# A change to a kernel

A Trainium2 kernel in raw Bass. Each change is traced through the code before it is run; then its result is given, and at the end why.

## The inputs

From the reference program:

~~~python
kernel_name = 'mk_gnn_preln_d4_gnn_r32_743ca8'
~~~

The reference program's inputs, by name, type and shape:

~~~text
x: float32 [625, 512]
src: int32 [20000]
dst: int32 [20000]
edge_type_10: int32 [20000]
edge_weight: float32 [20000]
node_vec1: float32 [625, 1]
L0_gnn_W1: float32 [512, 512]
L0_gnn_b1: float32 [512]
L0_gnn_W2: float32 [512, 512]
L0_gnn_b2: float32 [512]
L1_gnn_W1: float32 [512, 64]
L1_gnn_b1: float32 [64]
L1_gnn_W2: float32 [64, 512]
L1_gnn_b2: float32 [512]
L2_gnn_f_w1: float32 [64, 16]
L2_gnn_f_b1: float32 [16]
L2_gnn_f_w2: float32 [16, 16]
L2_gnn_f_b2: float32 [16]
L2_gnn_s1_w: float32 [4, 16, 512]
L2_gnn_s1_b: float32 [4, 512]
L2_gnn_b1_w: float32 [4, 16, 512]
L2_gnn_b1_b: float32 [4, 512]
L2_gnn_wq: float32 [4, 512, 512]
L2_gnn_bq: float32 [4, 512]
L2_gnn_wk: float32 [4, 512, 512]
L2_gnn_bk: float32 [4, 512]
L2_gnn_wv: float32 [4, 512, 512]
L2_gnn_bv: float32 [4, 512]
L2_gnn_wo: float32 [4, 512, 512]
L2_gnn_bo: float32 [4, 512]
L2_gnn_s2_w: float32 [4, 16, 512]
L2_gnn_s2_b: float32 [4, 512]
L2_gnn_b2_w: float32 [4, 16, 512]
L2_gnn_b2_b: float32 [4, 512]
L2_gnn_m_w1: float32 [4, 512, 512]
L2_gnn_m_b1: float32 [4, 512]
L2_gnn_m_w2: float32 [4, 512, 512]
L2_gnn_m_b2: float32 [4, 512]
L3_gnn_Wq: float32 [2, 512, 512]
L3_gnn_bq: float32 [2, 512]
L3_gnn_Wk: float32 [2, 512, 512]
L3_gnn_bk: float32 [2, 512]
L3_gnn_Wv: float32 [2, 512, 512]
L3_gnn_bv: float32 [2, 512]
L3_gnn_Ws: float32 [2, 512, 512]
L3_gnn_bs: float32 [2, 512]
L3_gnn_W1: float32 [512, 1024]
L3_gnn_b1: float32 [1024]
L3_gnn_W2: float32 [1024, 512]
L3_gnn_b2: float32 [512]
L3_gnn_ln_g: float32 [512]
L3_gnn_ln_b: float32 [512]
~~~

## The kernel

This version passes the check below. Parts that the changes do not touch are left out, as marked.

~~~python
from contextlib import ExitStack
import concourse.bass as bass
import numpy as np
from concourse import mybir
FP32, F32R = mybir.dt.float32, mybir.dt.float32r
BF16, FP16, I32 = mybir.dt.bfloat16, mybir.dt.float16, mybir.dt.int32
ALU = mybir.AluOpType
ACT = mybir.ActivationFunctionType
N, D, E = 625, 512, 20000
TILES, R = 5, 125
C = D // 128
H2 = 314
W = 2 * H2
SLOTS = 4
PASSES = ((0, 0), (0, 1), (1, 0))
NOEDGE = -1.0e30
EPS = 1e-5
BLOCKS, HEADS2 = 4, 4
LAYERS, HEADS3 = 2, 8
SCALE2, SCALE3 = float(np.sqrt(D // HEADS2)), float(np.sqrt(D // HEADS3))
HID = 64
RING_P = 5
SMALL_RING = 8
COND = 16
ET = E // R
# ... lines 26 to 32 stand in the diff
        self.at, self.uses = {}, [0] * SLOTS
        for i, n in enumerate(names):
            if n != "-":
                assert n not in self.at, n
                self.at[n] = (i % SLOTS, self.uses[i % SLOTS])
                self.uses[i % SLOTS] += 1
        self.before = list(counts)
        counts[:] = [b + times * n for b, n in zip(counts, self.uses)]
    def count(self, name, it):
        s, k = self.at[name]
        return it * self.uses[s] + (self.before[s] + k)
# ... lines 44 to 55 left out
    def __init__(self, sem, per_body=0):
        self.sem, self.per_body, self.n, self.it = sem, per_body, 0, 0
# ... lines 58 to 60 left out
    def done(self, ins):
        ins.then_inc(self.sem, 1)
        self.n += 1
# ... lines 64 to 99 left out
spo0 scale:s0_0 ws2 scale:s0_1 spo1 scale:s0_2 spo2 scale:s0_3 scale:s0_4 row1:0 scale:s1_0 row1:1 scale:s1_1
row1:2 row1:3 scale:s1_2 scale:s1_3 row1:4 scale:s1_4 scale:s2_0 scale:s2_1 scale:s2_2 scale:s2_3 spp0
scale:s2_4 spf0 spp1 scale:s3_0 scale:s3_1 scale:s3_2 scale:s3_3 scale:s3_4 spo3 rstd:n2_0 spf1 spp2 rstd:n2_1
# ... lines 103 to 137 left out
spw0 spw1 scale:s0_0 scale:s0_1 spw2 scale:s0_2 spw3 scale:s0_3 scale:s0_4 scale:s1_0 scale:s1_1 scale:s1_2
scale:s1_3 scale:s1_4 scale:s2_0 scale:s2_1 scale:s2_2 scale:s2_3 scale:s2_4 scale:s3_0 scale:s3_1 scale:s3_2
scale:s3_3 scale:s3_4 scale:s4_0 scale:s4_1 scale:s4_2 scale:s4_3 scale:s4_4 spq0 spq1 scale:s5_0 scale:s5_1
scale:s5_2 scale:s5_3 spk0 spk1 scale:s5_4 scale:s6_0 spv0 spv1 scale:s6_1 scale:s6_2 scale:s6_3 scale:s6_4
scale:s7_0 scale:s7_1 scale:s7_2 scale:s7_3 scale:s7_4 spv2 spv3 spq2 spq3 spk2 spk3
# ... lines 143 to 149 left out
def build(nc, a, out):
    sizes = dict(res=10240, mask=12576, w0=16384, w1=16384, w2=16384, yt=20480, qk=20096, v=20480,
                 p=12576, pt=25120, ot=20096, ws=8192, cond=2528, rows=6144, small=4096)
# ... lines 153 to 157 left out
    def sb(name, region, shape, dtype=FP32, skip=0):
        return nc.alloc_sbuf_tensor_at(name, shape, dtype, offset=at[region] + skip, align_bytes=16)
# ... lines 160 to 169 left out
    def wide(s, p0=0, p1=128):
        return ps[s][p0:p1, :].rearrange("p (a b) -> p a b", a=2)[:, :, 0:H2]
# ... lines 172 to 180 left out
    ident = small("ident", [128, 128])
# ... lines 182 to 201 left out
    vtmp = sb("vtmp", "ot", [R, 2, D])
# ... lines 203 to 209 left out
    pt = pair("pt", "pt", [R, TILES, W])
    ot = pair("ot", "ot", [128, C, W])
# ... lines 212 to 215 left out
    def sem(name):
        return nc.alloc_semaphore(name)
# ... lines 218 to 222 left out
    def matmul3(pe, out_ap, lhs, rhs, count, ready=None):
        for kk in range(count):
# ... lines 225 to 228 left out
            for n, (i, j) in enumerate(PASSES):
# ... lines 230 to 232 left out
    def pe_wide(pe, jobs, name, it, lhs, rhs, count, m=128, ready=None, parts=(0, 1)):
        s = jobs.acquire(pe, name, it) if 0 in parts else jobs.at[name][0]
        for half in parts:
            ins = matmul3(pe, ps[s][0:m, 512 * half:512 * half + H2], lhs,
                          lambda j, kk: rhs(j, kk)[:, H2 * half:H2 * half + H2], count, None if half else ready)
# ... lines 238 to 242 left out
    def pe_transposes(pe, jobs, name, it, source, count, rows_in, rows_out):
        s = jobs.acquire(pe, name, it)
        for b in range(count):
            ins = pe.transpose(ps[s][0:rows_out, 128 * b:128 * b + rows_in], source(b),
                               ident[0:rows_in, 0:rows_in])
        ins.then_inc(jobs.filled[s], 1)
    def t_slice(t):
        return slice(t * R, (t + 1) * R)
    def proj(weights, act):
        return (lambda c: (lambda i, kk: weights[i][:, kk, c * 128:(c + 1) * 128])), (lambda j, kk: act[j][:, kk, :])
    def split_weights(pool, steps, slot, split_sem, pieces=range(C), cols=D):
        for kk in pieces:
            own(pool)
            steps.done(pool.tensor_scalar(w[slot][0][:, kk, 0:cols], w_raw[slot][:, kk, 0:cols], 1.0, 1.0,
                                          ALU.mult, ALU.mult))
# ... lines 258 to 265 left out
    def pool_rstd(pool, steps, t, rstd_done):
        own(pool)
        steps.done(pool.tensor_scalar(rstd[:, t:t + 1], mv[:, t, 1:2], EPS, 1.0, ALU.add, ALU.mult))
# ... lines 269 to 272 left out
        pool.tensor_scalar(nmr[:, t:t + 1], mv[:, t, 0:1], rstd[:, t:t + 1], -1.0, ALU.mult,
                           ALU.mult).then_inc(rstd_done, 1)
    def act_hi(act, jobs, name, it, out_ap, in_ap, hi_done, bias=0.0):
        jobs.wait_filled(act, name, it)
        act.activation(out_ap, in_ap, ACT.Identity, bias=bias).then_inc(hi_done, 1)
    def pe_scores(pe, jobs, h, t, it, qs, ks, r0, r1):
        pe_wide(pe, jobs, f"s{h}_{t}", it, lambda i, kk: qs[i][r0:r1, t_slice(t)], lambda j, kk: ks[j][r0:r1, :], 1, R)
# ... lines 280 to 283 left out
    def pe_values(pe, jobs, h, c, it, parts=(0, 1), order=()):
        for part in parts:
# ... lines 286 to 289 left out
            pe_wide(pe, jobs, f"pv{h}", it, lambda i, kk: v[i][:, kk, c * 128:(c + 1) * 128],
                    lambda j, kk: pt[j][:, kk, :], TILES, parts=(part,))
    def dve_scores(dve, jobs, u, it, scale):
# ... lines 293 to 296 left out
        dve.tensor_tensor_reduce(out=halves(prob[:, u % RING_P, :]), in0=wide(s, 0, R),
                                 in1=halves(mask[:, u % TILES, :]), scale=-scale, scalar=1e20, op0=ALU.add,
                                 op1=ALU.min, accum_out=low[:, o:o + 1]).then_inc(jobs.drained[s], 1)
    def act_exp(act, jobs, u, it, exp_done):
        jobs.wait_drained(act, f"s{u // TILES}_{u % TILES}", it)
        o = u % SMALL_RING
        act.activation(prob[:, u % RING_P, :], prob[:, u % RING_P, :], ACT.Exp, bias=low[:, o:o + 1], scale=-1.0,
                       accum_out=denom[:, o:o + 1]).then_inc(exp_done, 1)
    def dve_inverse(dve, steps, u, it, units, exp_done, rinv_done):
        dve.wait_ge(exp_done, it * units + u + 1)
        o = u % SMALL_RING
        steps.done(dve.tensor_scalar(rinv[:, o:o + 1], denom[:, o:o + 1], 1e-16, None, ALU.add))
        steps.wait(dve)
        dve.reciprocal(rinv[:, o:o + 1], rinv[:, o:o + 1]).then_inc(rinv_done, 1)
    def pool_inverse(pool, steps, u, ready):
# ... lines 312 to 314 left out
        steps.done(pool.tensor_scalar(rinv[:, o:o + 1], denom[:, o:o + 1], 1e-16, 1.0, ALU.add, ALU.mult))
        steps.wait(pool)
        steps.done(pool.tensor_tensor(rinv[:, o:o + 1], rinv[:, o:o + 1], neg_one[:, :], ALU.pow))
    def pool_scale(pool, u, it, units, rinv_done, scaled, count=None):
# ... lines 319 to 321 left out
        pool.tensor_scalar(prob[:, u % RING_P, :], prob[:, u % RING_P, :], rinv[:, o:o + 1], 1.0, ALU.mult,
                           ALU.mult).then_inc(scaled, 1)
    def pt_view(part, t):
        return pt[part][:, :, t_slice(t)]
    cnt = sb("cnt", "p", [R, TILES, W])
    cnt_i = cnt[:].bitcast(I32)
    ids = [sb(n, "rows", [R, ET], I32, skip) for n, skip in (("dst_i", 0), ("src_i", 640))]
    dstf = sb("dstf", "rows", [R, ET], FP32, 1280)
    srcf = sb("srcf", "rows", [R, ET], FP32, 1920)
    srcm = sb("srcm", "rows", [R, ET], FP32, 2560)
    srcv = sb("srcv", "rows", [R, ET], FP32, 3200)
    upper = sb("upper", "rows", [R, ET], FP32, 3840)
    node = sb("node", "qk", [R, W], FP16)
    OH = 8
# ... lines 336 to 348 stand in the diff
    s_ids, s_x, s_node, s_idf = sem("ids_loaded"), sem("x_loaded"), sem("node_made"), sem("ids_ready")
# ... lines 350 to 356 stand in the diff
    s_st, s_rs, s_hn, s_hh, s_hl = sem("a_stats"), sem("a_rstd"), sem("a_norm"), sem("a_hhi"), sem("a_hlo")
    s_pa, s_va = sem("a_pool_steps"), sem("a_dve_steps")
    s_ws0 = [sem(f"l0_w{n}_split") for n in range(3)]
    def column(dst, src):
        return dst, src
    with nc.Block() as block:
        @block.sync
        def _(sp):
            sp.dma_start(ids[0][:], a["dst"].rearrange("(p t) -> p t", t=ET)).then_inc(s_ids, 16)
            sp.dma_start(ids[1][:], a["src"].rearrange("(p t) -> p t", t=ET)).then_inc(s_ids, 16)
            sp.dma_start(x[:], a["x"].rearrange("(t p) f -> p t f", p=R)).then_inc(s_x, 16)
            sp.wait_ge(s_x, 16)
            for n, name in enumerate(("L0_gnn_W1", "L0_gnn_W2")):
                sp.dma_start(w_raw[n][:], a[name].rearrange("(c p) n -> p c n", p=128)).then_inc(s_wl[n], 16)
            with nc.allow_non_contiguous_dma("bias columns"):
# ... lines 372 to 374 left out
                    src = a[name] if pat == 1 else a[name].rearrange("b n -> (b n)")
                    sp.dma_start(dst[:], src.rearrange("(c p) -> p c", p=128)).then_inc(s_small, 16)
            sp.wait_ge(s_small, 8 * 16)
        @block.gpsimd
        def _(pool):
            steps = Steps(s_pa)
            pool.iota(node[:], [[1, W]], base=0, channel_multiplier=0,
                      allow_small_or_imprecise_dtypes=True).then_inc(s_node, 1)
            steps.done(pool.memset(ident[:], 0.0))
            steps.done(pool.memset(cnt[:], 0.0))
            steps.wait(pool)
# ... lines 386 to 405 stand in the diff
                pool.wait_ge(s_st, t + 1)
                pool_rstd(pool, steps, t, s_rs)
            for c in range(CHUNKS):
                add(c)
                if c < 2:
                    pool.wait_ge(s_wl[c], 16)
                    split_weights(pool, steps, c, s_ws0[c])
        @block.vector
        def _(dve):
            steps = Steps(s_va)
# ... lines 416 to 419 left out
            steps.done(dve.tensor_scalar(upper[:], srcf[:], float(H2), None, ALU.is_ge))
            steps.wait(dve)
            dve.tensor_scalar(srcv[:], upper[:], PACK - 1, 1.0, ALU.mult, ALU.add).then_inc(s_idf, 1)
            dve.scalar_tensor_tensor(out=srcm[:], in0=upper[:], scalar=-float(H2), in1=srcf[:], op0=ALU.mult,
                                     op1=ALU.add).then_inc(s_idf, 1)
            dve.wait_ge(s_idf, 3)
            dve.tensor_scalar(nsrcm[:], srcm[:], -1.0, None, ALU.mult).then_inc(s_idf, 1)
            dve.tensor_scalar(nsrcv[:], srcv[:], -1.0, None, ALU.mult).then_inc(s_idf, 1)
            dve.wait_ge(s_node, 1)
            def onehots(tile, o, first):
                if not first:
                    dve.wait_ge(s_ohu, tile - OH + 1)
                dve.tensor_scalar(oh_d[:, o, :], node[:], dstf[:, bass.ds(tile, 1)], None,
                                  ALU.is_equal).then_inc(s_oh, 1)
                if o not in OHA:
                    dve.tensor_scalar(oh_s[:, o, :], node[:, 0:H2], srcm[:, bass.ds(tile, 1)],
# ... lines 436 to 448 stand in the diff
                for o in range(OH):
                    onehots(c * CT + OH + o, o, False)
                    if c == 0 and o >= OH - TILES:
                        if o == OH - TILES:
                            dve.wait_ge(s_x, 16)
                        dve_stats(dve, steps, o + TILES - OH, x[:, o + TILES - OH, :], s_st)
                    if c > 0 and o < TILES:
                        unpack(c - 1, o)
                with dve.Fori(2, CT // OH) as j:
                    for o in range(OH):
                        onehots(j * OH + (c * CT + o), o, False)
                if c == 1:
                    for t in range(TILES):
                        dve.wait_ge(s_hh, t + 1)
                        dve.tensor_tensor(h_pair[1][:, t, :], res[:, t, :], h_pair[0][:, t, :].bitcast(FP32),
                                          ALU.subtract).then_inc(s_hl, 1)
            for m in range(TILES + 1):
                if m < TILES:
# ... lines 467 to 473 stand in the diff
            act.wait_ge(s_idf, 5)
            act.wait_ge(s_node, 1)
            def move(c):
                for m in range(TILES):
# ... lines 478 to 485 stand in the diff
                    if not first:
                        act.wait_ge(s_oha, nth - len(OHA) + 1)
                    act.activation(away[:, n, :], node[:, 0:H2], ACT.Abs,
                                   bias=nsrcm[:, bass.ds(tile, 1)]).then_inc(s_away, 1)
                    act.wait_ge(s_away, nth + 1)
                    if not first:
                        act.wait_ge(s_ohu, tile - OH + 1)
                    act.activation(oh_s[:, o, :], away[:, n, :], ACT.Relu, bias=srcv[:, bass.ds(tile, 1)],
                                   scale=nsrcv[:, bass.ds(tile, 1)]).then_inc(s_oha, 1)
            for c in range(CHUNKS):
                onehots(c, 0, c == 0)
                if c > 0:
                    move(c - 1)
                onehots(c, 1)
                if c == 0:
                    onehots(c, 2)
                    for t in range(TILES):
                        act.wait_ge(s_rs, t + 1)
                        act.activation(res[:, t, :], x[:, t, :], ACT.Relu, bias=nmr[:, t:t + 1],
                                       scale=rstd[:, t:t + 1]).then_inc(s_hn, 1)
                        act.wait_ge(s_hn, t + 1)
                        act.activation(h_pair[0][:, t, :], res[:, t, :], ACT.Copy).then_inc(s_hh, 1)
                    onehots(c, 3)
                else:
                    with act.Fori(2, CT // OH) as j:
                        onehots(c, j)
            move(CHUNKS - 1)
            for m in range(TILES):
                act.wait_ge(s_last, m + 1)
                act.activation(cnt[:, m, H2:W], cnt_i[:, m, H2:W], ACT.Copy).then_inc(s_float, 1)
        @block.tensor
        def _(pe):
            before = [sum(1 if p in OHA else 2 for p in range(o + 1)) for o in range(OH)]
            by_act = [sum(p in OHA for p in range(o + 1)) for o in range(OH)]
            GROUPS = CT // OH
            def ready(c, j, o):
                pe.wait_ge(s_oh, j * before[-1] + (c * GROUPS * before[-1] + before[o]))
                if by_act[o]:
                    pe.wait_ge(s_oha, j * by_act[-1] + (c * GROUPS * by_act[-1] + by_act[o]))
            def count(c, o, m, start=False, stop=False):
                return pe.matmul(bank((c * TILES + m) % 8), oh_d[:, o, t_slice(m)], oh_s[:, o, :], start=start, stop=stop)
            def edge_tile(c, j, o, stop=False):
                ready(c, j, o)
                for m in range(TILES):
                    ins = count(c, o, m, stop=stop)
                ins.then_inc(s_ohu, 1)
            for c in range(CHUNKS):
                FREE = range(3) if c else range(TILES)
                for o in range(2):
                    ready(c, 0, o)
# ... lines 536 to 542 stand in the diff
                ins.then_inc(s_ohu, 2)
                for o in range(2, OH):
                    edge_tile(c, 0, o)
                with pe.Fori(1, GROUPS - 1) as j:
                    for o in range(OH):
                        edge_tile(c, j, o)
                if c < CHUNKS - 1:
                    for o in range(OH):
                        edge_tile(c, GROUPS - 1, o, o == OH - 1)
                    pe.wait_ge(s_ohu, (c + 1) * CT)
                    pe.sem_inc(s_cf, TILES)
                else:
                    for m in range(TILES):
# ... lines 556 to 559 left out
                        ins.then_inc(s_cf, 1)
    bi = pair("bi", "pt", [R, TILES, W])
    ai_hi = sb("ai_hi", "ot", [R, TILES, W], F32R)
    ai_lo = sb("ai_lo", "ot", [R, 3, W], F32R, TILES * W * 4)
# ... lines 564 to 571 left out
    r_sum = sb("r_sum", "pt", [R, TILES, HID], FP32, 8 * W * 4)
# ... lines 573 to 581 left out
    noise = sb("noise", "pt", [64, W])
    phase = sb("phase", "pt", [64, W], FP32, W * 4)
    turns = sb("turns", "pt", [64, W], I32, 2 * W * 4)
    angle = sb("angle", "pt", [64, W], FP32, 3 * W * 4)
    emb = sb("emb", "pt", [64, W], FP32, 4 * W * 4)
    pre = sb("pre", "pt", [COND, W], FP32, 5 * W * 4)
    sig = sb("sig", "pt", [COND, W], FP32, 6 * W * 4)
    CONST = 8 * W * 4 + TILES * HID * 4
    act1 = sb("act1", "pt", [32, W], FP32, CONST)
    f_w1 = sb("f_w1", "pt", [64, COND], FP32, CONST + W * 4)
    f_w2 = sb("f_w2", "pt", [COND + 1, 128], FP32, CONST + W * 4 + 64)
    f_b1 = sb("f_b1", "pt", [COND, 1], FP32, CONST + W * 4 + 592)
    freq = sb("freq", "pt", [64, 1], FP32, CONST + W * 4 + 624)
    quarter = sb("quarter", "pt", [64, 1], FP32, CONST + W * 4 + 656)
    shift = sb("shift", "pt", [64, 1], FP32, CONST + W * 4 + 688)
# ... lines 597 to 621 left out
    def load_ws(sp, which, it):
        for quad in range(4):
            for n, kind in enumerate("sb"):
                sp.dma_start(ws_raw[32 * quad:32 * quad + COND, n, :],
                             block_of(f"L2_gnn_{kind}{which}_w", it).rearrange("a c n -> (a c) n")).then_inc(s_wsl, 16)
                sp.dma_start(ws_raw[32 * quad + COND:32 * quad + COND + 1, n, :],
                             block_of(f"L2_gnn_{kind}{which}_b", it)).then_inc(s_wsl, 16)
    WS_DMAS = 16
    def split_ws(pool, steps):
        own(pool)
        steps.done(pool.tensor_scalar(ws[:], ws_raw[:], 1.0, 1.0, ALU.mult, ALU.mult))
# ... lines 633 to 638 left out
    with nc.Block() as block:
        @block.sync
        def _(sp):
# ... lines 642 to 669 left out
            sp.dma_start(mask_spill, cnt[:]).then_inc(s_sp, 16)
# ... lines 671 to 677 left out
        def _(pool):
# ... lines 679 to 686 left out
            for t in range(TILES):
                steps.done(pool.tensor_scalar(ai(0, t), cnt[:, t, :], 1.0, 1.0, ALU.mult, ALU.mult))
                steps.wait(pool)
                pool.tensor_tensor(ai(1, t), cnt[:, t, :], ai(0, t).bitcast(FP32),
                                   ALU.subtract).then_inc(s_ai, 1)
            pool.wait_ge(s_row, 16)
            for t in range(TILES):
                pool.tensor_tensor(x[:, t, :], x[:, t, :], b2row[:], ALU.add).then_inc(s_xb, 1)
            pool.wait_ge(s_wl[2], 48)
            steps.done(pool.tensor_scalar(w_l1[1][:, 0:W2COL + D], w_l1[0][:, 0:W2COL + D], 1.0, 1.0, ALU.mult,
                                          ALU.mult))
# ... lines 698 to 715 left out
            pool.tensor_scalar(freq[:], freq[:], float(np.float32(2 * np.pi / 16)), 1.0, ALU.mult,
                               ALU.mult).then_inc(s_k, 1)
# ... lines 718 to 736 left out
            for part in pt:
# ... lines 738 to 740 left out
        def _(act):
# ... lines 742 to 745 left out
            for t in range(TILES):
                s = jobs.wait_filled(act, f"b{t}")
                act.activation(mask[:, t, 0:N].rearrange("p (a b) -> p a b", a=TILES), blocks(s, TILES, R),
                               ACT.Copy).then_inc(s_hn, 1)
                act.activation(bi[0][:, t, 0:N].rearrange("p (a b) -> p a b", a=TILES), blocks(s, TILES, R),
                               ACT.Copy).then_inc(s_hi, 1)
# ... lines 752 to 756 left out
            for c in range(C):
# ... lines 758 to 760 left out
                act.activation(halves(rtmp[:, c % 2, :]), wide(s), ACT.Relu,
                               bias=b0c[:, c:c + 1]).then_inc(jobs.drained[s], 1)
# ... lines 763 to 767 left out
            act.activation(halves(pre[:]), wide(s, 0, COND), ACT.Identity, bias=f_b1[:, 0:1]).then_inc(jobs.drained[s], 1)
            jobs.wait_drained(act, "c1")
            act.activation(sig[:], pre[:], ACT.Exp, scale=-1.0).then_inc(s_ex, 1)
            for t in range(TILES + 1):
                if t < TILES:
                    act.wait_ge(s_rs, t + 1)
                    act.activation(res[:, t, :], x[:, t, :], ACT.Relu, bias=nmr[:, t:t + 1],
                                   scale=rstd[:, t:t + 1]).then_inc(s_hn, 1)
                if t > 0:
                    s = jobs.at[f"y{t - 1}"][0]
                    act_hi(act, jobs, f"y{t - 1}", 0, ht1[0][:, :, t_slice(t - 1)], blocks(s, C), s_hi)
# ... lines 779 to 781 left out
            act.activation(halves(cond[:]), wide(s), ACT.Copy).then_inc(s_c2, 1)
            for t in range(TILES):
                act.wait_ge(s_rs, TILES + t + 1)
                act.activation(res[:, t, :], x[:, t, :], ACT.Relu, bias=nmr[:, t:t + 1],
                               scale=rstd[:, t:t + 1]).then_inc(s_hn, 1)
        @block.vector
        def _(dve):
# ... lines 789 to 796 left out
            def make_mask(n):
                counts, over, t = (mask, SCALE2, n) if n < TILES else (cnt, SCALE3, n - TILES)
# ... lines 799 to 802 left out
                diagonal = counts[:, t, t_slice(t)]
                steps.done(dve.tensor_tensor(diagonal, diagonal, ident[0:R, 0:R], ALU.subtract))
# ... lines 805 to 809 left out
                steps.done(dve.tensor_scalar(counts[:, t, :], counts[:, t, :], 0.0, NOEDGE, ALU.is_equal, ALU.mult))
                steps.wait(dve)
                dve.wait_ge(s_ln, n + 1)
                dve.scalar_tensor_tensor(out=counts[:, t, :], in0=scratch[:], scalar=over, in1=counts[:, t, :],
                                         op0=ALU.mult, op1=ALU.add).then_inc(s_m, 1)
            def embed_noise():
                dve.wait_ge(s_in, 48)
                dve.wait_ge(s_k, 4)
                steps.done(dve.tensor_scalar(phase[:], noise[:], freq[:, 0:1], None, ALU.mult))
                steps.wait(dve)
                steps.done(dve.tensor_scalar(turns[:], phase[:], float(1 / (2 * np.pi)), quarter[:, 0:1], ALU.mult,
                                             ALU.add))
                steps.wait(dve)
                steps.done(dve.scalar_tensor_tensor(out=angle[:], in0=turns[:], scalar=-TWO_PI_HIGH, in1=phase[:],
                                                    op0=ALU.mult, op1=ALU.add))
                steps.wait(dve)
                steps.done(dve.scalar_tensor_tensor(out=phase[:], in0=turns[:], scalar=-TWO_PI_LOW, in1=angle[:],
                                                    op0=ALU.mult, op1=ALU.add))
                steps.wait(dve)
                steps.done(dve.tensor_scalar(angle[:], phase[:], shift[:, 0:1], 3.14159, ALU.add, ALU.min))
                steps.wait(dve)
                dve.tensor_scalar(phase[:], angle[:], -3.14159, None, ALU.max).then_inc(s_ang, 1)
            def act_one():
                dve.wait_ge(s_ex, 1)
                steps.done(dve.tensor_scalar(sig[:], sig[:], 1.0, None, ALU.add))
# ... lines 835 to 837 left out
                dve.tensor_tensor(act1[0:COND, :], pre[:], sig[:], ALU.mult).then_inc(s_a1, 1)
# ... lines 839 to 856 left out
            def residual(name, t):
                s = jobs.wait_filled(dve, name)
                dve.tensor_tensor(x[:, t, :], ps[s][0:R, 0:D], x[:, t, :], ALU.add).then_inc(jobs.drained[s], 1)
            def lo_y(t):
                lo(f"y{t}", ht1[1][:, :, t_slice(t)], lambda s: blocks(s, C), ht1[0][:, :, t_slice(t)])
# ... lines 862 to 872 left out
            dve.tensor_tensor(r_sum[:], ps[s][0:R, 0:TILES * HID].rearrange("p (a b) -> p a b", a=TILES),
                              b1row[:].rearrange("p (a b) -> p a b", a=1).to_broadcast([R, TILES, HID]),
                              ALU.add).then_inc(jobs.drained[s], 1)
# ... lines 876 to 897 left out
        def _(pe):
            for t in range(TILES):
                pe_transposes(pe, jobs, f"b{t}", 0, lambda b: cnt[:, b, t_slice(t)], TILES, R, R)
# ... lines 901 to 908 left out
            def condition(name):
                s = jobs.acquire(pe, name)
                for half in range(2):
                    cols = slice(half * H2, half * H2 + H2)
                    if name == "c1":
                        ins = pe.matmul(ps[s][0:COND, 512 * half:512 * half + H2], f_w1[:], emb[:, cols], start=True,
                                        stop=True)
                    else:
                        ins = pe.matmul(ps[s][:, 512 * half:512 * half + H2], f_w2[:], act1[0:COND + 1, cols],
                                        start=True, stop=True)
                ins.then_inc(jobs.filled[s], 1)
            def r_tile(t):
                jobs.wait_drained(pe, f"y{t}")
                return matmul3(pe, ps[r_slot][0:R, t * HID:(t + 1) * HID], lambda i, kk: ht1[i][:, kk, t_slice(t)],
                               lambda j, kk: w_l1[1 + j][:, kk * HID:(kk + 1) * HID], C)
            for name in tail[:-2]:
                t = int(name[1]) if name != "r" else 0
                if name[0] == "o":
                    pe_natural(pe, jobs, name, 0, lambda i, kk: ft[i][:, kk, t_slice(t)],
# ... lines 928 to 949 left out
            for t in range(TILES):
                pe_natural(pe, jobs, f"p{t}", 0, lambda i, kk: gt[i][:, t_slice(t)],
# ... lines 952 to 961 left out
    enc = sb("enc", "ot", [128, C, W])
    acc = sb("acc", "ot", [128, C, W], FP32, C * W * 4)
# ... lines 964 to 983 left out
    qd = [[sb(f"q_{p}{n}_doubled", "qk", [128, W], F32R, (2 * n + i) * W * 4) for i, p in enumerate("eo")] for n in range(2)]
    kd = [[sb(f"k_{p}{n}_both", "qk", [128, W], F32R, (4 + 2 * n + i) * W * 4) for i, p in enumerate("eo")] for n in range(2)]
    ql = [[sb(f"q_{p}{n}_low", "ws", [128, W], F32R, (2 * n + i) * W * 4) for i, p in enumerate("eo")] for n in range(2)]
    def load_row3(sp, n, src):
        sp.dma_start(rows[n][:], src).then_inc(s_row3[n], 16)
    xe = sb("xe", "pt", [R, TILES, D])
# ... lines 990 to 995 left out
    hi_index = {n: i for i, n in enumerate(hi_order)}
# ... lines 997 to 1007 left out
    def norm_count(which, it):
        return it * 2 * TILES + (which - 1) * TILES
# ... lines 1010 to 1013 left out
    def middle_sp(sp):
        for n, name in enumerate(("L2_gnn_bv", "L2_gnn_bo", "L2_gnn_m_b2")):
# ... lines 1016 to 1061 left out
    def pool_rstd_only(pool, steps, count, t):
        pool.wait_ge(s_st, count + (t + 1))
        own(pool)
        steps.done(pool.tensor_scalar(rstd[:, t:t + 1], mv[:, t, 1:2], EPS, 1.0, ALU.add, ALU.mult))
# ... lines 1066 to 1068 left out
    def middle_pool(pool):
        first = Steps(s_pm1)
        loop = Steps(s_pm, 2 * TILES + 2 * 2 + 6 * C)
        last = Steps(s_pm2)
        def weights(steps, n, it, loads, pieces=range(C)):
            pool.wait_ge(s_wl2[n], it * 32 + 16 * loads)
            split_weights(pool, steps, n, s_wsp[n], pieces)
        for t in range(TILES):
            pool_rstd_only(pool, first, norm_count(1, 0), t)
        weights(first, 1, 0, 1)
        weights(first, 2, 0, 1)
        def run(it, jobs, at, more):
            steps = loop if more else last
            steps.body(it if more else 0)
            def add_row(n, t, done):
                pool.wait_ge(s_rows[n], it * 16 + 16)
                pool.tensor_tensor(res[:, t, :], res[:, t, :], rows[n][:], ALU.add).then_inc(done, 1)
            for op in LOOP_POOL:
# ... lines 1087 to 1089 left out
                if kind == "scale":
# ... lines 1091 to 1110 left out
            else:
                pool.wait_ge(s_x, 16)
                for t in range(TILES):
                    pool.wait_ge(s_xb2, it * TILES + t + 1)
                    pool.tensor_tensor(res[:, t, :], res[:, t, :], xe[:, t, :], ALU.add).then_inc(s_xin, 1)
# ... lines 1116 to 1118 left out
                for n, (even, odd) in enumerate(ql):
# ... lines 1120 to 1134 left out
                for part in pt:
                    pool.memset(part[:, :, N:W].bitcast(FP32), 0.0).then_inc(s_ptpad, 1)
        body(pool, run)
    def add_residual(dve, jobs, at, name, t):
        s = jobs.wait_filled(dve, name, at)
        dve.tensor_tensor(res[:, t, :], ps[s][0:R, 0:D], res[:, t, :], ALU.add).then_inc(jobs.drained[s], 1)
    def scale_part(dve, jobs, at, name, t, count, s_y):
# ... lines 1142 to 1145 left out
        s_y.done(dve.scalar_tensor_tensor(out=y0[:, t % 2, :], in0=res[:, t, :], scalar=mv[:, t, 0:1], in1=ps[s][0:R, 0:D],
                                          op0=ALU.subtract, op1=ALU.mult))
    def shift_part(dve, jobs, at, name, t, count, s_y):
# ... lines 1149 to 1153 left out
        dve.scalar_tensor_tensor(out=y2[:, t % 2, :], in0=y0[:, t % 2, :], scalar=rstd[:, t:t + 1], in1=ps[s][0:R, D:2 * D],
                                 op0=ALU.mult, op1=ALU.add).then_inc(jobs.drained[s], 1)
    def norm_lo(dve, jobs, at, name, t, count):
        dve.wait_ge(s_hi, count)
        s = jobs.at[name][0]
        dve.tensor_tensor(yt[1][:, :, t_slice(t)], blocks(s, C), yt[0][:, :, t_slice(t)].bitcast(FP32),
                          ALU.subtract).then_inc(jobs.drained[s], 1)
    def e_lo(dve, t):
        dve.wait_ge(s_eh, t + 1)
        s = last_jobs.at[f"e{t}"][0]
        dve.tensor_tensor(yt[1][:, :, t_slice(t)], blocks(s, C), yt[0][:, :, t_slice(t)].bitcast(FP32),
                          ALU.subtract).then_inc(last_jobs.drained[s], 1)
    def v_bias3(dve, jobs, layer, t):
# ... lines 1167 to 1170 left out
        dve.tensor_tensor(xn[:, t % 2, :], ps[s][0:R, 0:D], rows[0][:], ALU.add).then_inc(jobs.drained[s], 1)
# ... lines 1172 to 1175 left out
    def v_bias(dve, jobs, at, block, t):
# ... lines 1177 to 1180 left out
        dve.tensor_tensor(vtmp[:, t % 2, :], ps[s][0:R, 0:D], rows[0][:], ALU.add).then_inc(jobs.drained[s], 1)
# ... lines 1182 to 1185 left out
    def middle_dve(dve):
        first = Steps(s_vm1)
        for t in range(TILES):
            dve_stats(dve, first, t, res[:, t, :], s_st)
        for t in range(TILES):
            scale_part(dve, first_jobs, 0, f"n1_{t}", t, norm_count(1, 0), first)
            if t > 0:
                norm_lo(dve, first_jobs, 0, f"a1_{t - 1}", t - 1, t)
            shift_part(dve, first_jobs, 0, f"n1_{t}", t, norm_count(1, 0), first)
# ... lines 1195 to 1204 left out
        last = Steps(s_vm2)
        def run(it, jobs, at, more):
            steps = loop if more else last
# ... lines 1208 to 1211 left out
            for op in LOOP_DVE:
# ... lines 1213 to 1216 left out
                if kind == "sc":
# ... lines 1218 to 1221 left out
                    dve.tensor_tensor_reduce(out=halves(prob[:, u % RING_P, :]), in0=wide(s, 0, R),
                                             in1=halves(mask[:, u % TILES, :]), scale=-1 / SCALE2, scalar=1e20,
                                             op0=ALU.add, op1=ALU.min,
# ... lines 1225 to 1231 left out
                elif kind == "lo" and name[0] in "qk":
                    s = wait_hi(name)
                    buf, bias = (q, bq2) if name[0] == "q" else (k, bk2)
                    dve.scalar_tensor_tensor(out=halves(buf[t % 2][1][:]), in0=wide(s),
                                             scalar=bias[:, bass.ds(it * C + t, 1)],
                                             in1=halves(buf[t % 2][0][:]).bitcast(FP32), op0=ALU.add,
                                             op1=ALU.subtract).then_inc(jobs.drained[s], 1)
                elif kind == "lo" and name[0] == "p":
                    s = wait_hi(name)
                    dve.tensor_tensor(halves(ot[1][:, t, :]), wide(s), halves(ot[0][:, t, :]).bitcast(FP32),
# ... lines 1242 to 1284 left out
    def v_hi3(act, jobs, layer, t):
        jobs.wait_drained(act, f"v{t}")
        act.activation(vs_hi(t), by_head(xn[:, t % 2, :]), ACT.Copy).then_inc(s_vh3, 1)
    def v_hi(act, jobs, at, block, t):
# ... lines 1289 to 1291 left out
        act.activation(v[0][:, t, :], vtmp[:, t % 2, :], ACT.Copy).then_inc(s_vh, 1)
    def middle_act(act):
        act.wait_ge(s_xs, TILES * 16)
        for name in first_norm:
            t = int(name[-1])
            s = first_jobs.at[name][0]
            if name[0] == "a":
                act_hi(act, first_jobs, name, 0, yt[0][:, :, t_slice(t)], blocks(s, C), s_hi)
            elif name[0] == "v":
                v_hi(act, first_jobs, 0, 0, t)
        def run(it, jobs, at, more):
            for op in LOOP_ACT:
# ... lines 1304 to 1307 left out
                if kind == "exp":
# ... lines 1309 to 1311 left out
                    act.activation(prob[:, u % RING_P, :], prob[:, u % RING_P, :], ACT.Exp, bias=low[:, o:o + 1],
                                   scale=-1.0, accum_out=denom[:, o:o + 1]).then_inc(s_ex, 1)
                elif kind == "relu":
                    jobs.wait_filled(act, name, at)
                    act.activation(wide(s), wide(s), ACT.Relu, bias=bm2[:, bass.ds(it * C + t, 1)]).then_inc(s_fr, 1)
                elif kind == "vh":
                    v_hi(act, jobs, at, it + 1, t)
                elif name[0] == "f":
                    act.wait_ge(s_fr, it * C + f_order.index(name) + 1)
                    act.activation(halves(ht[0][:, t, :]), wide(s), ACT.Copy).then_inc(s_fh, 1)
                elif name[0] in "qk":
                    buf, bias = (q, bq2) if name[0] == "q" else (k, bk2)
                    act_hi(act, jobs, name, at, halves(buf[t % 2][0][:]), wide(s), s_hi, bias[:, bass.ds(it * C + t, 1)])
                elif name[0] == "t":
                    act_hi(act, jobs, name, at, pt_view(0, t), blocks(s, TILES, R), s_hi)
                elif name[0] == "p":
                    act_hi(act, jobs, name, at, halves(ot[0][:, t, :]), wide(s), s_hi)
                else:
                    act_hi(act, jobs, name, at, yt[0][:, :, t_slice(t)], blocks(s, C), s_hi)
        body(act, run)
        for name in ("N0", "e0", "N1", "e1", "N2", "e2", "N3", "v0", "e3", "N4", "v1", "v2", "e4", "v3", "v4"):
            t = int(name[1])
            if name[0] == "N":
                act.wait_ge(s_rs, norm_count(1, BLOCKS) + t + 1)
                act.activation(xe[:, t, :], res[:, t, :], ACT.Relu, bias=nmr[:, t:t + 1],
                               scale=rstd[:, t:t + 1]).then_inc(s_hn, 1)
            elif name[0] == "e":
                s = last_jobs.wait_filled(act, name)
                act.activation(enc[:, :, t_slice(t)], blocks(s, C), ACT.Copy).then_inc(s_enc, 1)
                act.activation(yt[0][:, :, t_slice(t)], blocks(s, C), ACT.Copy).then_inc(s_eh, 1)
            else:
                v_hi3(act, last_jobs, 0, t)
    def middle_pe(pe):
        def weights_ready(n, block, which):
            pe.wait_ge(s_wsp[n], block * 2 * C + which * C)
        lhs_q, rhs_y = proj(w[1], yt)
        lhs_k, _ = proj(w[2], yt)
        def modulation(jobs, at, name, block):
# ... lines 1350 to 1352 left out
            for n in range(2):
                ins = pe.matmul(ps[s][0:R, D * n:D * n + D], cond[:, t_slice(t)], ws[:, n, :], start=True, stop=True)
# ... lines 1355 to 1363 left out
        def first_values(name):
# ... lines 1365 to 1368 left out
            pe_natural(pe, last_jobs, name, 0, lambda i, kk: yt[i][:, kk, t_slice(t)],
                       lambda j, kk: w[0][j][:, kk, :], C)
        def natural_piece(jobs, at, name, parts, lhs, rhs, t):
            s = jobs.acquire(pe, name, at) if 0 in parts else jobs.at[name][0]
            for kk in [*range(C - 1)] * (0 in parts) + [C - 1] * (1 in parts):
                for n, (i, j) in enumerate(PASSES):
                    ins = pe.matmul(ps[s][0:R, 0:D], lhs[i][:, kk, t_slice(t)], rhs[j][:, kk, :],
# ... lines 1376 to 1380 left out
        def v_tile(jobs, at, name, block):
# ... lines 1382 to 1385 left out
            pe_natural(pe, jobs, name, at, lambda i, kk: yt[i][:, kk, t_slice(t)],
# ... lines 1387 to 1394 left out
        def run(it, jobs, at, more):
            for name in loop_steps if more else last_steps:
# ... lines 1397 to 1430 left out
                elif kind == "o":
# ... lines 1432 to 1438 left out
                    natural_piece(jobs, at, name, parts, ot, w[0], t)
# ... lines 1440 to 1457 left out
    def layers_sp(sp):
        for it, jobs in enumerate(layer_jobs):
# ... lines 1460 to 1482 left out
    def layers_pool(pool):
        steps = Steps(s_pt)
        for it in range(LAYERS):
            for op in LAYER_POOL:
                if op[:5] == "scale":
# ... lines 1488 to 1495 left out
    def layers_dve(dve):
        steps = Steps(s_vt)
        for it, jobs in enumerate(layer_jobs):
            def wait_hi(name):
                dve.wait_ge(s_hi3, it * len(hi_order3) + hi_order3.index(name) + 1)
            for op in LAYER_DVE:
# ... lines 1502 to 1514 left out
                elif kind == "lo":
# ... lines 1516 to 1519 left out
                    if name[0] == "q":
                        high, lower, l0, bias = qd[c % 2][odd], ql[c % 2][odd], p0, bq3
                    else:
                        high, lower, l0, bias = kd[c % 2][odd], kd[c % 2][odd], 64 - p0, bk3
                    dve.scalar_tensor_tensor(out=halves(lower[l0:l0 + 64, :]), in0=wide(s, p0, p1),
                                             scalar=bias[p0:p1, b:b + 1], in1=halves(high[p0:p1, :]).bitcast(FP32),
                                             op0=ALU.add, op1=ALU.subtract).then_inc(jobs.drained[s] if odd else s_even, 1)
                elif kind == "acw":
# ... lines 1528 to 1532 left out
                    dve.scalar_tensor_tensor(out=halves(acc[:, c, :]), in0=wide(s), scalar=bs3[:, it * C + c:it * C + c + 1],
                                             in1=halves(enc[:, c, :]), op0=ALU.add, op1=ALU.add).then_inc(jobs.drained[s], 1)
                elif kind == "acp":
# ... lines 1536 to 1540 left out
                    steps.done(dve.tensor_tensor(into, wide(s, p0, p0 + 64), into, ALU.add))
                    steps.wait(dve)
                    dve.tensor_tensor(into, wide(s, 64 - p0, 128 - p0), into, ALU.add).then_inc(jobs.drained[s], 1)
# ... lines 1544 to 1554 left out
    def layers_act(act):
        for it, jobs in enumerate(layer_jobs):
            for op in LAYER_ACT:
# ... lines 1558 to 1564 left out
                elif kind == "hi":
                    c, odd = int(name[1]), int(name[2] == "o")
                    p0, p1 = 64 * odd, 64 * odd + 64
                    buf, bias = (qd, bq3) if name[0] == "q" else (kd, bk3)
                    act_hi(act, jobs, name[:2], 0, halves(buf[c % 2][odd][p0:p1, :]), wide(jobs.at[name[:2]][0], p0, p1),
                           s_hi3, bias[p0:p1, it * C + c:it * C + c + 1])
                elif kind == "du":
# ... lines 1572 to 1574 left out
                    act.activation(high[64 - 64 * odd:128 - 64 * odd, :], high[64 * odd:64 * odd + 64, :].bitcast(FP32),
                                   ACT.Copy).then_inc(s_du, 1)
                elif it + 1 == LAYERS:
                    continue
                elif kind == "xh":
                    c = int(name)
                    if c == 0:
                        for last in (f"q{C - 1}", f"k{C - 1}", f"w{C - 1}"):
                            jobs.wait_filled(act, last)
                    jobs.wait_drained(act, f"pv{2 * c + 1}")
                    act.activation(yt[0][:, c, :], acc[:, c, :], ACT.Copy).then_inc(s_xh, 1)
                else:
                    v_hi3(act, jobs, it + 1, int(name[1]))
    def layers_pe(pe):
        for it, jobs in enumerate(layer_jobs):
            ops = {n: proj(w[slot], yt) for n, slot in (("q", 1), ("k", 2), ("w", 0))}
            def values(name, parts):
# ... lines 1592 to 1598 left out
                for kk in [*range(C - 1)] * (0 in parts) + [C - 1] * (1 in parts):
                    for n, (i, j) in enumerate(PASSES):
                        ins = pe.matmul(ps[s][0:R, 0:D], yt[i][:, kk, t_slice(t)], w[0][j][:, kk, :],
# ... lines 1602 to 1604 left out
            for name in LAYER_PE:
# ... lines 1606 to 1618 left out
                elif kind == "s":
# ... lines 1620 to 1631 left out
                    for half in range(2):
                        for n, part in enumerate((qd, ql)):
                            ins = pe.matmul(ps[s][0:R, 512 * half:512 * half + H2], part[c % 2][odd][:, t_slice(t)],
                                            kd[c % 2][odd][:, H2 * half:H2 * half + H2], start=n == 0, stop=n == 1)
# ... lines 1636 to 1640 left out
                else:
# ... lines 1642 to 1646 left out
                    for part in parts:
                        tiles = [f"t{h}_{t}" for t in range(TILES)][0:(3, TILES)[part]]
                        jobs.wait_drained(pe, max(tiles, key=lo_order3.index))
                        for kk in range(TILES):
                            both = vs[:, kk, h // 2, 2 * (h % 2):2 * (h % 2) + 2, :].rearrange("p e f -> p (e f)")
                            for j in range(2):
                                ins = pe.matmul(ps[s][:, 512 * part:512 * part + H2], both,
                                                pt[j][:, kk, H2 * part:H2 * part + H2],
# ... lines 1655 to 1678 left out
    z = sb("z", "pt", [R, TILES, D])
    nrm = sb("nrm", "pt", [R, TILES, D], FP32, TILES * D * 4)
# ... lines 1681 to 1689 left out
    def lo_t(dve, t):
        dve.wait_ge(s_hi, t + 1)
        s = jobs.at[f"a{t}"][0]
        dve.tensor_tensor(yt[1][:, :, t_slice(t)], blocks(s, C), yt[0][:, :, t_slice(t)].bitcast(FP32),
                          ALU.subtract).then_inc(jobs.drained[s], 1)
    def hi_t(act, t):
        s = jobs.at[f"a{t}"][0]
        act_hi(act, jobs, f"a{t}", 0, yt[0][:, :, t_slice(t)], blocks(s, C), s_hi)
    with nc.Block() as block:
# ... lines 1699 to 1711 left out
        def _(pool):
# ... lines 1713 to 1718 left out
            for t in range(TILES):
                pool.tensor_tensor(xo[:, t, :], xo[:, t, :], res[:, t, :], ALU.add).then_inc(s_xs, 1)
                jobs.wait_filled(pool, f"a{t}")
                pool.tensor_tensor(nrm[:, t, :], nrm[:, t, :], rows[0][:], ALU.add).then_inc(s_nb, 1)
# ... lines 1723 to 1730 left out
        def _(dve):
            steps = Steps(s_vd_)
            def affine(t, n, out_ap):
# ... lines 1734 to 1736 left out
                steps.done(dve.tensor_tensor(y1[:], xn[:, t % 2, :], rows[1][:], ALU.mult))
                steps.wait(dve)
                dve.tensor_tensor(out_ap, y1[:], rows[2][:], ALU.add).then_inc(s_n, 1)
# ... lines 1740 to 1756 left out
            def result(t):
                affine(t, 1, y2[:, t % 2, :])
                dve.wait_ge(s_n, TILES + t + 1)
                dve.tensor_tensor(xo[:, t, :], y2[:, t % 2, :], xo[:, t, :], ALU.add).then_inc(s_o, 1)
            for t in range(TILES):
                s = jobs.wait_filled(dve, f"p{t}")
                dve.tensor_tensor(z[:, t, :], ps[s][0:R, 0:D], nrm[:, t, :], ALU.add).then_inc(jobs.drained[s], 1)
# ... lines 1764 to 1773 left out
        def _(act):
            for t in range(TILES):
                s = jobs.wait_filled(act, f"n{t}")
                act.activation(z[:, t, :], ps[s][0:R, 0:D], ACT.Copy).then_inc(jobs.drained[s], 1)
            def normalise(t, n):
# ... lines 1779 to 1781 left out
                act.activation(xn[:, t % 2, :], z[:, t, :], ACT.Identity, bias=nmr[:, t:t + 1],
                               scale=rstd[:, t:t + 1]).then_inc(s_hn, 1)
# ... lines 1784 to 1788 left out
            for c in range(2 * C):
# ... lines 1790 to 1792 left out
                act.activation(halves(ftmp[:, c % 2, :]), wide(s), ACT.Relu,
                               bias=b1c3[:, c:c + 1]).then_inc(jobs.drained[s], 1)
# ... lines 1795 to 1797 left out
        def _(pe):
            for t in range(TILES):
                pe_transposes(pe, jobs, f"n{t}", 0, lambda b: acc[:, b, t_slice(t)], C, 128, R)
# ... lines 1801 to 1819 left out
            for t in range(TILES):
                pe_natural(pe, jobs, f"p{t}", 0, lambda i, kk: ut[i][:, kk, t_slice(t)],
# ... lines 1822 to 1842 left out
~~~

## The check

Each version is built for the chip and then run in the instruction-level simulator with its race detector on. The run must end, and the outputs must be finite and agree with the reference within bounds. A version can fail by a data race, a semaphore race, a deadlock, NaN or inf, wrong values, a read of memory that it has not written, or a refusal by the build. The simulator fills memory that was never written with NaN and refuses most reads of bytes that still belong to an earlier tile.

## Change 1, to the kernel above

~~~diff
--- before.py
+++ after.py
@@ -26,7 +26,6 @@
 CHUNKS = 5
 CT = ET // CHUNKS
 PACK = float(1 << 12)
-BITS = 12
 class Jobs:
     def __init__(self, ring, names, times=1):
         self.filled, self.drained, counts = ring
@@ -336,13 +335,13 @@
     oh_d = sb("oh_d", "qk", [R, OH, W], BF16, 1280)
     oh_s = sb("oh_s", "qk", [R, OH, H2], BF16, 1280 + OH * W * 2)
     HALF = TILES * H2 * 4 + 8
-    OHA = (2, 5)
+    OHA = (1, 3, 5, 7)
     nsrcm = sb("nsrcm", "rows", [R, ET], FP32, 4480)
     nsrcv = sb("nsrcv", "rows", [R, ET], FP32, 5120)
     away = sb("away", "qk", [R, len(OHA), H2], BF16, 1280 + OH * W * 2 + OH * H2 * 2)
-    words = sb("words", "pt", [R, TILES, H2], I32)
+    offset = sb("offset", "pt", [R, 1])
     above = sb("above", "ot", [R, TILES, H2], I32)
-    below = sb("below", "ot", [R, TILES, H2], I32, HALF)
+    below = sb("below", "ot", [R, TILES, H2], FP32, HALF)
     h_pair = pair("h", "yt", [R, TILES, D])
     def bank(n, cols=H2):
         return ps[n // 2][0:R, 512 * (n % 2):512 * (n % 2) + cols]
@@ -350,7 +349,7 @@
     s_wl = [sem(f"w{n}_loaded") for n in range(3)]
     s_small = sem("columns_loaded")
     s_oh, s_oha, s_away, s_ohu = sem("onehots_ready"), sem("onehots_of_act_ready"), sem("distances"), sem("onehots_used")
-    s_cf, s_words = sem("counts_filled"), sem("counts_moved")
+    s_cf = sem("counts_filled")
     s_last, s_float = sem("last_counts_added"), sem("counts_as_floats")
     s_above, s_below = sem("counts_above"), sem("counts_below")
     s_added, s_zero = sem("counts_added"), sem("counts_set")
@@ -386,20 +385,26 @@
             steps.done(pool.affine_select(out=ident[:], in_=ident[:], compare_op=ALU.not_equal, fill=1.0, base=0,
                                           pattern=[[-1, 128]], channel_multiplier=1))
             steps.done(pool.memset(neg_half[:], -0.5))
+            steps.done(pool.memset(offset[:], -0.49))
             steps.done(pool.memset(neg_one[:], -1.0))
             steps.wait(pool)
             for m in range(TILES):
-                pool.tensor_copy(cnt_i[:, m, t_slice(m)], ident[0:R, 0:R]).then_inc(s_zero, 1)
+                first, last = m * R, (m + 1) * R
+                middle = min(max(first, H2), last)
+                if middle > first:
+                    pool.tensor_copy(cnt[:, m, first:middle], ident[0:R, 0:middle - first]).then_inc(s_zero, 1)
+                if middle < last:
+                    pool.tensor_copy(cnt_i[:, m, middle:last], ident[0:R, middle - first:R]).then_inc(s_zero, 1)
             def add(c):
                 for m in range(TILES):
                     n = c * TILES + m
-                    before = (s_zero, TILES) if c == 0 else (s_added, 2 * (n - TILES) + 2)
+                    before = (s_zero, TILES + 1) if c == 0 else (s_added, 2 * (n - TILES) + 2)
                     pool.wait_ge(*before)
-                    pool.wait_ge(s_above, n + 1)
                     if c < CHUNKS - 1:
                         pool.wait_ge(s_below, n + 1)
-                        pool.tensor_tensor(cnt_i[:, m, 0:H2], cnt_i[:, m, 0:H2], below[:, m, :],
+                        pool.tensor_tensor(cnt[:, m, 0:H2], cnt[:, m, 0:H2], below[:, m, :],
                                            ALU.add).then_inc(s_added, 1)
+                    pool.wait_ge(s_above, n + 1)
                     pool.tensor_tensor(cnt_i[:, m, H2:W], cnt_i[:, m, H2:W], above[:, m, :],
                                        ALU.add).then_inc(s_added if c < CHUNKS - 1 else s_last, 1)
             for t in range(TILES):
@@ -436,13 +441,11 @@
                                       srcv[:, bass.ds(tile, 1)], ALU.is_equal, ALU.mult).then_inc(s_oh, 1)
             def unpack(c, m):
                 n = c * TILES + m
-                dve.wait_ge(s_words, n + 1)
+                dve.wait_ge(s_above, n + 1)
                 if c > 0:
                     dve.wait_ge(s_added, 2 * (n - TILES) + 2)
-                dve.tensor_scalar(above[:, m, :], words[:, m, :], BITS, None,
-                                  ALU.logical_shift_right).then_inc(s_above, 1)
-                dve.tensor_scalar(below[:, m, :], words[:, m, :], (1 << BITS) - 1, None,
-                                  ALU.bitwise_and).then_inc(s_below, 1)
+                dve.scalar_tensor_tensor(out=below[:, m, :], in0=above[:, m, :], scalar=-PACK, in1=bank(n % 8),
+                                         op0=ALU.mult, op1=ALU.add).then_inc(s_below, 1)
             for c in range(CHUNKS):
                 for o in range(OH):
                     onehots(c * CT + o, o, c == 0)
@@ -467,7 +470,7 @@
                     unpack(CHUNKS - 1, m)
                 if m > 0:
                     dve.wait_ge(s_below, (CHUNKS - 1) * TILES + m)
-                    dve.tensor_tensor(cnt[:, m - 1, 0:H2], cnt_i[:, m - 1, 0:H2], below[:, m - 1, :],
+                    dve.tensor_tensor(cnt[:, m - 1, 0:H2], cnt[:, m - 1, 0:H2], below[:, m - 1, :],
                                       ALU.add).then_inc(s_float, 1)
         @block.scalar
         def _(act):
@@ -478,8 +481,9 @@
                     n = c * TILES + m
                     act.wait_ge(s_cf, n + 1 if c == CHUNKS - 1 else (c + 1) * TILES)
                     if c > 0:
-                        act.wait_ge(s_below, n - TILES + 1)
-                    act.activation(words[:, m, :], bank(n % 8), ACT.Copy).then_inc(s_words, 1)
+                        act.wait_ge(s_added, 2 * (n - TILES) + 2)
+                    act.activation(above[:, m, :], bank(n % 8), ACT.Identity, bias=offset[:, 0:1],
+                                   scale=1 / PACK).then_inc(s_above, 1)
             def onehots(c, j, first=False):
                 for n, o in enumerate(OHA):
                     tile, nth = j * OH + (c * CT + o), j * len(OHA) + (c * (CT // OH) * len(OHA) + n)
@@ -536,7 +540,7 @@
                     for m in FREE:
                         ins = count(c, o, m, start=o == 0)
                 if c > 0:
-                    pe.wait_ge(s_words, (c + 1) * TILES - 8)
+                    pe.wait_ge(s_below, (c + 1) * TILES - 8)
                     for o in range(2):
                         for m in range(3, TILES):
                             ins = count(c, o, m, start=o == 0)
~~~

### Trace

1. The hunks in order.
 - `BITS` goes.
 - `OHA` grows from `(2, 5)` to `(1, 3, 5, 7)`. `away` grows to four slots. `words` goes. `offset` [R,1] takes the start of `pt`. `below` becomes FP32.
 - Semaphore `s_words` goes.
 - Pool sets `offset`, splits the identity writes of `cnt` into float and integer halves, and waits for `s_zero` at `TILES + 1`. `add` does `below` before `above`.
 - `unpack` waits on `s_above`, then computes `below = -PACK*above + bank(n % 8)` in one DVE instruction.
 - The last DVE add reads `cnt` instead of `cnt_i`.
 - Act's `move` writes `above` straight from the bank and waits on `s_added`.
 - PE's wait before reusing banks goes from `s_words` to `s_below`.

2. Sizes. ET = 20000/125 = 160, CT = 32, OH = 8, GROUPS = 4. `away` starts at 1280 + 8·628·2 + 8·314·2 = 16352 bytes and takes 4·314·2 = 2512, ending at 18864 of the 20096 in `qk`. `below` starts at 6288 and ends at 12568 of 20096 in `ot`. Both fit.

3. Is `offset` set before Act reads it? Pool runs the memset through `steps.done` and then `steps.wait(pool)`, before it reaches `pool_rstd`, which raises `s_rs`. Act's first `move(0)` is in c = 1, after `act.wait_ge(s_rs, t + 1)` in c = 0. The order holds through `s_rs`.

4. Identity split and its count. For m = 0, 1 the columns end at 250, all below 314: one write each. For m = 2, first = 250, last = 375, middle = 314: two writes. For m = 3, 4: one integer write each. The total is 6 = `TILES + 1`, which matches the new wait.

5. One-hot counts. Per group `before[-1]` is 4·1 + 4·2 = 12 and `by_act[-1]` is 4. Act's `nth` strides by `len(OHA)` = 4 per group, and DVE skips `oh_s` for exactly those o. `away` slot n is reused after `s_oha >= nth - 3`, which is the Relu that read it. Consistent.

6. Operands of the new instructions. The `scalar_tensor_tensor` has one PSUM tensor (`bank`) and one SBUF tensor. The Trainium skill's PSUM page allows a VectorE instruction at most one tensor input from PSUM, so this is within the rule. Act's `Identity` takes an SBUF [R,1] bias and an immediate scale, also ordinary.

7. Bank sharing. Act reads bank n%8 and then raises `s_above`; DVE reads the same bank only after `s_above >= n + 1`. Those two reads are ordered. PE must not rewrite the bank before the DVE read, and so its wait was moved to `s_below`. For c = 1, m = 3 and 4 give n = 8 and 9, banks 0 and 1, last holding n = 0 and 1; the wait is `s_below >= 2*5 - 8 = 2`. The threshold is the right one for the hazard.

8. Who can raise `s_below` to 2, and when? Only `unpack(0, 0)` and `unpack(0, 1)`. In DVE's program these stand in c = 1 inside the second `for o in range(OH)`:
 `onehots(c * CT + OH + o, o, False)` and later `if c > 0 and o < TILES: unpack(c - 1, o)`.
 For o = 0 the one-hot comes first, with tile = 32 + 8 + 0 = 40. Its entry is `dve.wait_ge(s_ohu, tile - OH + 1)`, that is `s_ohu >= 33`.

9. What is `s_ohu` at that point? PE raises it by one per tile of chunk 0 (its first two tiles together as 2), giving 32 when chunk 0 ends; PE itself waits for `s_ohu` 32 before `pe.sem_inc(s_cf, TILES)`. In chunk 1, PE does tiles o = 0, 1 for `FREE = range(3)`, with no increment on those matmuls. Then `pe.wait_ge(s_below, 2)` stands. Only afterwards come the matmuls for m = 3, 4 and `ins.then_inc(s_ohu, 2)`, which would make it 34.

10. The cycle: DVE at tile 40 needs `s_ohu` 33, which PE gives only past `s_below >= 2`. `s_below` 1 and 2 need `unpack(0, 0)` and `unpack(0, 1)`, which sit behind tile 40 and then tile 41 on DVE's own stream. Could a unit slip past? The waits are on each engine's in-order program, and the VectorE queue is a strict FIFO, so no.

11. Does any other line break the cycle? The first DVE loop of c = 1 (tiles 32 to 39) waits for `s_ohu` 25 to 32, all from chunk 0, and contains no `unpack`. Act's `onehots(1, 0)` needs at most 32 for o = 7, then `move(0)` waits `s_cf >= 5`, met, and raises `s_above` to 5. Act then goes to `onehots(1, 1)`, whose o = 1 tile is 41 and needs `s_ohu` 34: it also stops. Pool's `add(0)` waits `s_below >= 1`. No engine left can raise `s_below` or `s_ohu`.

12. Why the earlier wait did not close the ring: `s_words` was raised by Act in `move(0)`, ahead of any wait on chunk 1's `s_ohu`; for later chunks `move` needed `s_below` of the chunk before. The new threshold puts a DVE instruction in that place, one that lies behind PE's own increment.

13. Remaining places. In a middle chunk, c = 3 waits `s_below >= 12`; that needs `unpack(2, 0)` and `unpack(2, 1)`, behind tile 104, which needs `s_ohu` 97 while PE stands at 96. The last chunk, c = 4, waits 17, needing `unpack(3, 0)` and `(3, 1)`, behind tile 136 and `s_ohu` 129. The same ring would recur. The float range of `above` and its conversion to I32 come after the stop and cannot show first.

14. Weighing. Space, operand forms, `offset` order and bank order close. The ring between PE's `s_below` wait and DVE's `s_ohu` wait at chunk 1 does not depend on timing, so it comes on every schedule, before any value leaves the first block. The forecast is a deadlock, with PE, DVE, Act and Pool all stopped early in chunk 1.

Verdict before the run: it deadlocks (chance of passing: 3 in 100).

### Result

The version deadlocked.

~~~text
DeadlockException: Deadlock detected!
simulate(): machine quiescent with 29 timeline(s) still parked — deadlock:
  core 0 I-1334: parked on SemWait { wait: SyncWait { sync_type: semaphore, id: 112, ant_name: Some("onehots_used"), wait_mode: sem_ge_imm, wait_value: Some(34), wait_reg: None }, receive_overhead_ns: 8 }
  core 0 I-207: parked on SemWait { wait: SyncWait { sync_type: semaphore, id: 117, ant_name: Some("counts_below"), wait_mode: sem_ge_imm, wait_value: Some(1), wait_reg: None }, receive_overhead_ns: 35 }
  core 0 I-2134: parked on SemWait { wait: SyncWait { sync_type: semaphore, id: 117, ant_name: Some("counts_below"), wait_mode: sem_ge_imm, wait_value: Some(2), wait_reg: None }, receive_overhead_ns: 29 }
[cut]
~~~

## Trying a fix

Steps 8 to 11 found it. `onehots_used` 34 is Act's tile 41; `counts_below` 1 is Pool's `add(0)`; 2 is PE's moved wait. DVE's wait for 33 is not in the cut message. A DVE order with two unpacks ahead of tile `c * CT + OH` keeps PE's bank guard.

~~~diff
--- before.py
+++ after.py
@@ -450,4 +450,7 @@
                 for o in range(OH):
                     onehots(c * CT + o, o, c == 0)
+                if c > 0:
+                    for m in range(2):
+                        unpack(c - 1, m)
                 for o in range(OH):
                     onehots(c * CT + OH + o, o, False)
@@ -456,5 +459,5 @@
                             dve.wait_ge(s_x, 16)
                         dve_stats(dve, steps, o + TILES - OH, x[:, o + TILES - OH, :], s_st)
-                    if c > 0 and o < TILES:
+                    if c > 0 and 2 <= o < TILES:
                         unpack(c - 1, o)
                 with dve.Fori(2, CT // OH) as j:
~~~

The early unpacks need `s_above` from `move(c - 1)`, which Act reaches after waits of at most `c * CT` on `s_ohu`, and `s_added` from the chunk before. PE then gets 2, 7, 12 and 17 in turn, and every count keeps its total. What could still fail was hidden by the stop: the rounding of `above` to I32, and whether unprinted lines use the start of `pt`. Both look sound, so a pass is the likelier outcome. Chance of passing: 84 in 100.

The patched version passed the check.

The pass bears out the cause and, under the simulator's check, the rounding of `above` and the place of `offset`; the patched version was not run on a chip. The patch cures the ring in chunks 1 to 4 by one reordering, with change 1 whole. With it, DVE's second group of one-hots starts after `move(c - 1)` has filled two tiles of `above`. The forecast's view of the start of `pt` rested on left-out lines.

## Why change 1 failed

The deciding rule comes from the code: each engine's waits stand in its own program order, so a wait can only be met by increments whose own engines can reach them. Before the change PE waited on `s_words`, which Act raised in `move(0)` ahead of its tile 42 (`OHA` was then `(2, 5)`), so no ring formed. A chip would hang too, since the Trainium skill's hang page names an unsatisfiable set of semaphore waits as a usual cause of hangs.

The trace in hindsight. The forecast was right, and by the real cause. Steps 8 to 10 decided it, and step 11's predictions for Act and Pool agree with the message.

Step 13 is false where it says that the float range of `above` "and its conversion to I32 come after the stop": `move(0)` writes all five tiles of `above` before Act stops, as step 11 itself states.

Step 3 leans on `steps.wait`, whose body is left out. The trace left open whether the new unpacking is numerically exact. The deadlocked run does not settle that; the patched version keeps the arithmetic and met the simulator's check.

To carry over. When a change moves the last reader of a PSUM bank to another engine and retargets the writer's wait to it, check that the new reader's place in its engine's program does not lie behind a wait that, directly or through other engines, needs something the writer signals only after its retargeted wait.
